# A change to a kernel

A Trainium2 kernel in raw Bass. Each change is traced through the code before it is run; then its result is given, and at the end why.

## The inputs

The reference program's inputs, by name, type and shape:

~~~text
x: float32 [64, 32, 512]
ctx_1024: float32 [64, 257, 512]
mask_Bx1x1xS2_fk0: float32 [64, 1, 1, 257]
L0_xattn_Wq: float32 [512, 512]
L0_xattn_bq: float32 [512]
L0_xattn_Wk: float32 [512, 512]
L0_xattn_bk: float32 [512]
L0_xattn_Wv: float32 [512, 512]
L0_xattn_bv: float32 [512]
L0_xattn_Wo: float32 [512, 512]
L0_xattn_bo: float32 [512]
L0_attn_in_proj_w: float32 [512, 2048]
L0_attn_conv_w: float32 [1024, 1, 4]
L0_attn_conv_b: float32 [1024]
L0_attn_x_proj_w: float32 [1024, 33]
L0_attn_dt_w: float32 [1024]
L0_attn_dt_b: float32 [1024]
L0_attn_A_log: float32 [1024, 16]
L0_attn_D: float32 [1024]
L0_attn_out_proj_w: float32 [1024, 512]
L0_ffn_w1: float32 [2048, 512]
L0_ffn_b1: float32 [2048]
L0_ffn_w2: float32 [512, 2048]
L0_ffn_b2: float32 [512]
~~~

## The kernel

This version passes the check below. Parts that the changes do not touch are left out, as marked.

~~~python
from contextlib import ExitStack
import concourse.bass as bass
import numpy as np
from concourse import mybir
P = 128
ALU = mybir.AluOpType
ACT = mybir.ActivationFunctionType
AX = mybir.AxisListType
F32 = mybir.dt.float32
BF16 = mybir.dt.bfloat16
RMAX = bass.bass_isa.ReduceOp.max
B, S, D = 64, 32, 512
KEYS = 257
H, DEPTH = 16, 32
DI, NS, TAPS = 1024, 16, 4
FF = 2048
DC, IC, FC = D // P, DI // P, FF // P
BT = P // S
NT = B // BT
# ... lines 20 to 28 left out
def wait(engine, semaphore, value):
    if isinstance(value, int) and value <= 0:
        return
    engine.wait_ge(semaphore, value)
def perceiver_kernel(nc, x, ctx_kv, mask, Wq, bq, Wk, bk, Wv, bv, Wo, bo, Win, conv_w, conv_b, Wx,
# ... lines 34 to 44 left out
    with ExitStack() as ctx:
        def sem(name):
            return ctx.enter_context(nc.semaphore(name))
        bank = [ctx.enter_context(nc.psum_tensor(f"bank{i}", [P, 512], F32)) for i in range(8)]
        def keep(name, shape, dt=F32):
            return ctx.enter_context(nc.sbuf_tensor(name, shape, dt))
        idf = keep("idf", [P, P])
# ... lines 52 to 57 left out
        def sb(name, shape, dt=F32):
            taken[0] += -(-4 * int(np.prod(shape[1:])) // 32) * 32
            return first.enter_context(nc.sbuf_tensor(name, shape, dt))
        wq_sb = sb("wq_sb", [P, DC, D])
        wk_sb = sb("wk_sb", [P, DC, D])
        wv_sb = sb("wv_sb", [P, DC, D])
# ... lines 64 to 69 left out
        convw = sb("convw", [P, IC, TAPS])
        chan = sb("chan", [P, 4, IC])
        A_sb = sb("A_sb", [P, IC, NS])
        consts = sb("consts", [P, 4])
        x1 = sb("x1", [P, D])
# ... lines 75 to 77 left out
        xs = sb("xs", [P, IC, P])
        zs = sb("zs", [P, IC, P])
        dt = sb("dt", [P, IC, P])
        u = sb("u", [P, IC, P])
        bcd = sb("bcd", [2 * NS + 1, P])
        before_rows = taken[0]
        BC = sb("BC", [P, 2 * NS + 1, P])
        x2 = sb("x2", [P, D])
# ... lines 86 to 92 stand in the diff
        lastT = sb("lastT", [P, DC, B])
        KT = sb("KT", [P, DC, KEYS + 1])
        V = sb("V", [P, 2, D])
        maskb = sb("maskb", [P, KEYS])
        maskn = sb("maskn", [P, KEYS])
        Pr = sb("Pr", [P, DC, KEYS])
        PT = sb("PT", [P, 2, DC, P])
        Q = sb("Q", [P, HC, P])
        oT = sb("oT", [P, DC, P])
        soft = sb("soft", [P, 3, DC])
# ... lines 103 to 116 stand in the diff
        staging.enter_context(nc.sbuf_tensor("under", [P, before_mamba // 4], F32))
        wstage = [staging.enter_context(nc.sbuf_tensor("wstage0", [P, WORDS], F32))]
        staging.enter_context(nc.sbuf_tensor("between", [P, (before_rows - before_mamba) // 4 - WORDS], F32))
        wstage.append(staging.enter_context(nc.sbuf_tensor("wstage1", [P, WORDS], F32)))
        staging.close()
        second = ExitStack()
        def sc(name, shape, dt=F32):
            return second.enter_context(nc.sbuf_tensor(name, shape, dt))
# ... lines 125 to 128 left out
        w2qT = sc("w2qT", [P, FC, D], BF16)
        second.close()
        third = ExitStack()
        def sd(name, shape, dt=F32):
            return third.enter_context(nc.sbuf_tensor(name, shape, dt))
# ... lines 134 to 155 left out
        last_rows = sem("last_rows")
# ... lines 157 to 163 left out
        bias_stored = sem("bias_stored")
# ... lines 165 to 189 left out
        xnT_psum = sem("xnT_psum")
# ... lines 191 to 196 left out
        xn2T_psum = sem("xn2T_psum")
# ... lines 198 to 209 left out
        bc_loaded = [sem("b_loaded"), sem("c_loaded")]
        dt_step = sem("dt_step")
        dt_act = sem("dt_act")
# ... lines 213 to 218 stand in the diff
        y_ready = sem("y_ready")
        out_psum = sem("out_psum")
# ... lines 221 to 224 left out
        xn3T_psum = sem("xn3T_psum")
# ... lines 226 to 231 left out
        wq_stored = [sem(f"wq_stored{i}") for i in range(4)]
# ... lines 233 to 252 left out
        fmax_step = sem("fmax_step")
        o_ready = sem("o_ready")
# ... lines 255 to 265 stand in the diff
                        (3, "w"): ((3, 0), (3, 1)), (3, "e"): ((4, 0), (4, 1))}
        def schedule(part, engine):
# ... lines 268 to 281 left out
            def interval(ta, tm, to, more):
                here, front, back = ta is not None, tm is not None, to is not None
                for b in range(BT):
# ... lines 285 to 347 left out
                    if b == 2 and front:
                        part.mamba_softplus(tm)
                        part.mamba_gate(tm, keys)
# ... lines 351 to 353 left out
                    if b == 0 and front:
                        part.mamba_taps(tm)
                    if b == 1 and front:
                        part.mamba_silu(tm)
                        if not here:
                            part.weights_transpose(1)
                    place("p")
                    if b == 2 and front:
# ... lines 362 to 379 stand in the diff
                        part.mamba_out(to)
                    if following:
# ... lines 382 to 384 left out
                    if b == 2 and front:
                        part.gate_silu(tm)
# ... lines 387 to 392 stand in the diff
                    place("e")
                    if b == 3 and front:
                        part.mamba_keep(tm)
                    if b == 3 and back:
                        part.out_transpose(to, keys)
# ... lines 398 to 401 left out
            interval(2, 1, 0, True)
            with engine.Fori(3, NT - 1) as t:
# ... lines 404 to 410 stand in the diff
            def weights_prepare(self, b, name): pass
            def weights_load(self): pass
            def weights_transpose(self, i): pass
            def kv_transpose(self, g, rows): pass
            def kv_keys(self, g, b, ta, tm, to, more): pass
# ... lines 416 to 448 left out
            def mamba_dt(self, t): pass
            def mamba_skip(self, t): pass
            def decays(self, t, halves): pass
            def scans(self, t, steps): pass
            def mamba_gated(self, t): pass
# ... lines 454 to 458 left out
            def ffn_prefetch(self): pass
# ... lines 460 to 468 left out
        def weight_piece(w, i):
            if i < 2:
                return w[0][FF // 2 * i:FF // 2 * (i + 1), :].rearrange("(i p) d -> p i d", p=P)
            return w[1][D // 2 * (i - 2):D // 2 * (i - 1), :].rearrange("(j p) f -> p j f", p=P)
        def weight_rows(tile, i):
            return tile.rearrange("p (a b) -> p a b", b=D if i < 2 else FF)
        def grouped(w, c):
# ... lines 476 to 481 stand in the diff
        @block.sync
        def _(sp):
# ... lines 484 to 490 stand in the diff
                for i, v in enumerate((bq, bk)):
                    for m in range(DC):
# ... lines 493 to 495 left out
            class Loads(Part):
                def load_context(self, g):
                    wait(sp, ctxT_psum, 2 * g)
                    sp.dma_start(ctx_sb[:], ctx_kv[g, 0:KF, :].rearrange("(h p) d -> p h d", p=P)
# ... lines 500 to 502 left out
                def bias_table(self):
                    sp.wait_ge(bias_ready, 1)
                    sp.dma_start(bias_dram, bias_rows).then_inc(bias_stored, 16)
                    sp.wait_ge(bias_stored, 16)
# ... lines 507 to 518 left out
                def load_x(self, t):
                    wait(sp, xbo_ready, t)
                    wait(sp, ln_done[0], t)
                    sp.dma_start(x_sb[:], x_rows[tile_rows(t), :]).then_inc(x_loaded, 16)
                    if isinstance(t, int) and t == 0:
                        rest_of_setup()
                def mamba_bcd(self, t, keys):
                    for i in range(2):
                        wait(sp, bc_loaded[i], 16 * t)
# ... lines 528 to 530 left out
                    sp.wait_ge(bcd_stored, 16 * (t + 1))
                    apart(sp)
                    wait(sp, dt_step, 10 * t)
# ... lines 534 to 540 stand in the diff
                def out_sum(self, t):
                    sp.wait_ge(x2_ready, t + 1)
                    apart(sp)
                    sp.dma_start(x2_dram[tile_rows(t), :], x2[:]).then_inc(x2_stored, 16)
                def out_transpose(self, t, keys):
                    sp.wait_ge(xn3T_copied, t + 1)
                    apart(sp)
# ... lines 548 to 553 left out
                    if b == BT - 1 and name == "e":
                        store_weight_piece(3)
# ... lines 556 to 561 stand in the diff
                    sp.wait_ge(x1_ready, NT)
                    for i in range(4):
                        sp.wait_ge(wq_stored[i], 16)
# ... lines 565 to 573 left out
            def store_weight_piece(i):
                sp.wait_ge(w_quantised, 2 * (i + 1))
                sp.dma_start(weight_piece((w1q_dram, w2q_dram), i), weight_rows(hb_words, i)).then_inc(wq_stored[i], 16)
# ... lines 577 to 616 left out
        @block.tensor
        def _(pe):
# ... lines 619 to 630 stand in the diff
            pe.wait_ge(last_vT_ready, 1)
            class Products(Part):
                def kv_transpose(self, g, rows):
                    wait(pe, v_copied, 2 * g)
                    wait(pe, xnT_copied, 1 if isinstance(g, int) and g == 1 else rows)
                    pe.wait_ge(ctx_loaded, 16 * (g + 1))
                    for i in range(2):
                        for c in (2 * i, 2 * i + 1):
                            for h in range(2):
                                at = (c % 2) * KF + h * P
                                last = pe.transpose(bank[i][:, at:at + P], ctx_sb[:, h, c * P:(c + 1) * P], idf[:])
                        last.then_inc(ctxT_psum, 1)
                def kv_keys(self, g, b, ta, tm, to, more):
                    wait(pe, k_copied, DC * g)
                    for j in range(2):
                        if b == 0 and j == 0 and to is not None:
                            wait(pe, xn3T_copied, to)
                        if b == 0 and j == 1:
                            wait(pe, x1_ready, ta)
                        if b == 1 and tm is not None:
                            pe.wait_ge(xpad_ready, 2 * tm + j + 1)
                        if b == 2 and j == 0 and tm is not None:
                            pe.wait_ge(bcd_copied, tm + 1)
                        if b == 3 and tm is not None:
                            pe.wait_ge(zs_ready, 2 * tm + j + 1)
# ... lines 656 to 671 left out
                def scores(self, g, t, b, to):
# ... lines 673 to 680 left out
                    if b == 3 and to is not None:
                        pe.wait_ge(x2_ready, to + 1)
                    apart(pe)
                    for j in range(HC):
                        for m in range(DC):
                            rows = slice(m * DEPTH, (m + 1) * DEPTH)
# ... lines 687 to 705 left out
                def bias_table(self):
                    pe.wait_ge(wo_loaded, 16)
                    for m in range(DC):
                        last = pe.matmul(bank[5][0:B, :], last_vT[:, m, :], wo_sb[:, m, :], start=(m == 0),
# ... lines 710 to 716 left out
                    last.then_inc(wo_psum, 1)
                def q_transpose(self, t):
# ... lines 719 to 725 stand in the diff
                        pe.wait_ge(k_copied, DC)
                        pe.wait_ge(wq_scaled, DC + 1)
                    if not (isinstance(t, int) and t < 2):
# ... lines 729 to 735 left out
                def mamba_transpose(self, t, keys):
                    if isinstance(t, int) and t == 0:
                        pe.wait_ge(w_loaded, 16 * OTHER_DMAS)
                    pe.wait_ge(ln_done[1], t + 1)
                    wait(pe, k_copied, keys - DC // 2)
# ... lines 741 to 747 stand in the diff
                        for c in range(DC):
                            n = (4 * q + e) * P
# ... lines 750 to 773 left out
                def mamba_out(self, t):
# ... lines 775 to 777 left out
                    for c in range(IC):
                        last = pe.matmul(bank[5][:], zs[:, c, :], wout_sb[:, c, :], start=(c == 0), stop=(c == IC - 1))
# ... lines 780 to 792 left out
                def out_transpose(self, t, keys):
                    pe.wait_ge(ln_done[2], t + 1)
# ... lines 795 to 801 stand in the diff
            with pe.Fori(0, NT * P // TB) as i:
                pe.wait_ge(xq_step, 2 * i + 2)
# ... lines 804 to 818 left out
        def _(act):
# ... lines 820 to 823 left out
            class Functions(Part):
# ... lines 825 to 839 left out
                def keys_copy(self, g, j):
                    wait(act, qk_psum, DC * g)
                    act.wait_ge(k_psum, 2 * g + j + 1)
                    for m in (2 * j, 2 * j + 1):
                        act.activation(KT[:, m, 0:KF], bank[6 + j][:, (m % 2) * KF:(m % 2 + 1) * KF],
                                       ACT.Identity, bias=bqkv[:, 1, m:m + 1]).then_inc(k_copied, 1)
# ... lines 846 to 849 left out
                def ln_q(self, t):
                    if isinstance(t, int) and t == 0:
                        act.wait_ge(early_loaded, 16 * EARLY_DMAS)
                        act.activation(A_sb[:], A_sb[:], ACT.Exp).then_inc(setup_act, 1)
                def q_transpose(self, t):
                    act.wait_ge(xnT_psum, t + 1)
                    wait(act, q_psum, t)
                    act.copy(xnT[:].rearrange("p c q -> p (c q)"), bank[0][:]).then_inc(xnT_copied, 1)
                def softmax(self, g):
                    for m in range(DC):
# ... lines 860 to 878 stand in the diff
                    for j in range(HC):
                        last = act.activation(Q[:, j, :], bank[7][:, j * P:(j + 1) * P], ACT.Identity,
# ... lines 881 to 886 left out
                def weigh_values(self, g, t, b):
# ... lines 888 to 890 left out
                    for j in range(HC):
                        rows = slice(j * DEPTH, (j + 1) * DEPTH)
                        act.copy(oT[rows, :, b * S:(b + 1) * S],
# ... lines 894 to 900 left out
                def mamba_transpose(self, t, keys):
                    if isinstance(t, int) and t == 0:
                        act.wait_ge(w_loaded, 16 * OTHER_DMAS)
                    act.wait_ge(xn2T_psum, t + 1)
# ... lines 905 to 912 left out
                def mamba_taps(self, t):
                    if isinstance(t, int) and t == 0:
                        act.wait_ge(w_quantised, 8)
                    wait(act, u_ready, 2 * t)
                    wait(act, bcd_psum, t)
                    act.wait_ge(xpad_ready, 2 * t + 2)
                    for c in range(IC):
                        act.activation(xs[:, c, :].rearrange("p (b s) -> p b s", s=S),
                                       xpad[:, c * BT:(c + 1) * BT, TAPS - 1:], ACT.Identity,
                                       scale=convw[:, c, TAPS - 1:TAPS], bias=chan[:, 0, c:c + 1]
                                       ).then_inc(tap_done, 1)
                def mamba_silu(self, t):
                    act.wait_ge(conv_done, (TAPS - 1) * IC * (t + 1))
                    act.activation(xs[:], xs[:], ACT.Silu).then_inc(xs_ready, 1)
                    act.preload_act_table_set("natural_log_exp_and_others")
                def mamba_bcd(self, t, keys):
                    act.wait_ge(bcd_psum, t + 1)
                    wait(act, bcd_stored, 16 * t)
                    act.copy(bcd[:], bank[6][0:2 * NS + 1, 0:P]).then_inc(bcd_copied, 1)
# ... lines 932 to 938 left out
                def mamba_softplus(self, t):
# ... lines 940 to 942 left out
                    act.activation(soft_tmp, soft_tmp, ACT.Exp, scale=-1.0).then_inc(dt_act, 1)
                    act.wait_ge(dt_act, 4 * t + 2)
                    for half in (slice(0, IC // 2), slice(IC // 2, IC)):
                        act.activation(soft_tmp[:, half, :], soft_tmp[:, half, :], ACT.Ln, bias=1.0).then_inc(dt_act, 1)
                def mamba_skip(self, t):
                    wait(act, y_ready, t)
                    act.wait_ge(xs_ready, t + 1)
                    for c in range(IC):
                        last = act.mul(xD[:, c, :], xs[:, c, :], chan[:, 3, c:c + 1])
                    last.then_inc(xsD_ready, 1)
                def decays(self, t, halves):
                    first = isinstance(t, int) and t == 0
                    for c, half in halves:
# ... lines 956 to 964 stand in the diff
                                dt[:, c, :].rearrange("p (b s) -> p b s", s=S)[:, :, 1:],
                                ACT.Exp, scale=A_sb[:, c, n:n + 1])
                        if half == 1:
                            last.then_inc(dA_ready, 1)
                def out_transpose(self, t, keys):
                    act.wait_ge(xn3T_psum, t + 1)
                    if not (isinstance(t, int) and t == 0):
# ... lines 972 to 979 left out
            with act.Fori(0, NT * P // TB) as i:
                for f in range(FC):
                    act.wait_ge(h_psum, FC * i + f + 1)
                    act.activation(h_sb[:, f, bass.ds(i * TB, TB)], bank[f % 8][:], ACT.Relu,
                                   scale=fs[:, 5, f:f + 1], bias=fs[:, 7, f:f + 1]).then_inc(h_ready, 1)
            act.wait_ge(f_scaled, 2)
            act.wait_ge(h_ready, 8 + FC * (NT * P // TB))
            with act.Fori(0, NT // 2) as i:
                for r in range(2):
                    blk = h_sb[:, :, tile_rows(2 * i + r)]
                    act.activation(blk, blk, ACT.Identity, scale=fg[:, 6:7], bias=fg[:, 7:8]).then_inc(hr_step, 1)
        @block.gpsimd
        def _(pool):
# ... lines 993 to 995 left out
            def rstd(i, t):
# ... lines 997 to 999 left out
                pool.tensor_scalar(stats[:, i, 8:9], stats[:, i, 7:8], LN_EPS, None, ALU.add).then_inc(ln_rstd[i], 1)
                pool.wait_ge(ln_rstd[i], 3 * t + 1)
                pool.tensor_tensor(stats[:, i, 9:10], stats[:, i, 8:9], consts[:, 0:1], ALU.pow).then_inc(ln_rstd[i], 1)
# ... lines 1003 to 1006 left out
            class Side(Part):
                def kv_keys(self, g, b, ta, tm, to, more):
                    wait(pool, scored, DC * g)
                    pool.wait_ge(mask_loaded, 16 * (g + 1))
                    apart(pool)
                    pool.tensor_scalar(maskn[:], maskb[:], -NEG, 1.0, ALU.mult, ALU.mult).then_inc(mask_scaled, 1)
                def ln_q(self, t):
                    rstd(0, t)
                def residual(self, t):
                    pool.wait_ge(x_loaded, 16 * (t + 1))
                    wait(pool, x1_ready, t)
                    if isinstance(t, int) and t == 0:
                        pool.tensor_copy(xbo[:], x_sb[:]).then_inc(xbo_ready, 1)
                    else:
                        pool.wait_ge(bias_loaded, 16 * BT * (t + 1))
                        apart(pool)
# ... lines 1023 to 1028 stand in the diff
                    pool.memset(xpad[:, :, 0:TAPS - 1], 0.0).then_inc(xpad_zeroed, 1)
                def out_norm(self, t):
                    rstd(2, t)
                    pool.wait_ge(ln_rstd[2], 3 * t + 3)
                    wait(pool, max_step, 2 * t)
                    apart(pool)
# ... lines 1035 to 1040 stand in the diff
                    apart(pool)
                    pool.tensor_copy(x2[:], x1[:]).then_inc(x1_kept, 1)
            schedule(Side(), pool)
# ... lines 1044 to 1048 left out
            with pool.Fori(0, NT // 4) as i:
                for q in range(4):
                    pool.wait_ge(x2_loaded[q], 16 * (i + 1))
                    pool.tensor_tensor(x2r[:, q, :], x2r[:, q, :], brow, ALU.add).then_inc(xb_ready, 1)
        @block.vector
# ... lines 1054 to 1060 stand in the diff
            dve.wait_ge(kv_loaded, 16 * KV_DMAS)
            dve.tensor_copy(KT[:, :, KF:KEYS], bqkv[:, 1, :].unsqueeze(2)).then_inc(kcol_ready, 1)
            dve.wait_ge(last_psum, 1)
            dve.tensor_tensor(last_vT, bank[2][:, 0:DC * B].rearrange("p (m b) -> p m b", b=B),
                              bqkv[:, 2, :].unsqueeze(2).broadcast_to([P, DC, B]), ALU.add).then_inc(last_vT_ready, 1)
            def layernorm_statistics(i, t, rows):
                dve.bn_stats(stats[:, i, 0:6], rows).then_inc(ln_stat[i], 1)
                wait(dve, ln_rstd[i], 3 * t)
                dve.wait_ge(ln_stat[i], 2 * t + 1)
                apart(dve)
                dve.bn_aggr(stats[:, i, 6:8], stats[:, i, 0:6]).then_inc(ln_stat[i], 1)
            steps = [0]
            def step(instruction):
                steps[0] += 1
                instruction.then_inc(fstep, 1)
                dve.wait_ge(fstep, steps[0])
            class Elementwise(Part):
# ... lines 1078 to 1094 left out
                def weights_scale(self, i):
# ... lines 1096 to 1100 left out
                    rows = weight_rows(wstage[i % 2][:], i)
                    for k in range(n):
                        at = n * (i % 2) + k
                        dve.tensor_scalar(rows[:, k, :], rows[:, k, :], fs[:, row + 1, at:at + 1], ROUND,
                                          ALU.mult, ALU.add).then_inc(w_scaled, 1)
                def weights_round(self, i, half):
                    if half == 0:
                        dve.wait_ge(w_scaled, (FC // 2, FC, FC + DC // 2, FC + DC)[i])
                        if i > 0:
                            dve.wait_ge(wq_stored[i - 1], 16)
# ... lines 1111 to 1118 left out
                def ln_q_rows(self, t):
                    if isinstance(t, int) and t == 0:
# ... lines 1121 to 1124 left out
                        dve.tensor_scalar(bqkv[:, 0, :], bqkv[:, 0, :], -QSCALE, None, ALU.mult).then_inc(wq_scaled, 1)
                        dve.wait_ge(wq_scaled, DC + 1)
                        dve.wait_ge(setup_act, 1)
                        dve.tensor_scalar(A_sb[:], A_sb[:], -1.0, None, ALU.mult).then_inc(setup_own, 1)
                        dve.wait_ge(setup_own, 2)
                def score_pass(self, g, m):
                    dve.wait_ge(qk_psum, DC * g + m + 1)
                    apart(dve)
                    dve.tensor_tensor_reduce(Pr[:, m, :], bank[2 + m][:, 0:KEYS], maskn[:], 1.0, HIGHEST,
                                             ALU.add, ALU.min, soft[:, 0, m:m + 1]).then_inc(scored, 1)
# ... lines 1135 to 1143 left out
                def x1_write(self, t):
# ... lines 1145 to 1148 left out
                    if isinstance(t, int) and t == 0:
                        dve.tensor_tensor(x1[:], bank[7][:], xbo[:], ALU.add).then_inc(x1_part, 1)
                        dve.wait_ge(x1_part, 1)
                        dve.wait_ge(bias_loaded, 16 * BT)
                        dve.tensor_tensor(x1[:], x1[:], bo_sb[:], ALU.add).then_inc(x1_ready, 1)
                    else:
                        dve.tensor_tensor(x1[:], bank[7][:], xbo[:], ALU.add).then_inc(x1_ready, 1)
                def bias_table(self):
                    dve.wait_ge(bias_psum, 1)
                    dve.wait_ge(early_loaded, 16 * EARLY_DMAS)
                    dve.tensor_tensor(bias_rows, bank[5][0:B, :], bo_sb[0:B, :], ALU.add).then_inc(bias_ready, 1)
                def mamba_norm(self, t):
                    dve.wait_ge(x1_ready, t + 1)
                    if isinstance(t, int) and t == 0:
                        dve.wait_ge(bias_stored, 16)
                        dve.wait_ge(w_loaded, 16 * OTHER_DMAS)
                    layernorm_statistics(1, t, x1[:])
                def mamba_conv(self, t):
                    dve.wait_ge(xpad_zeroed, t + 1)
                    for half in range(2):
                        for k in range(1, TAPS):
                            for c in range(4 * half, 4 * half + 4):
# ... lines 1171 to 1173 left out
                                if k == 1:
                                    dve.wait_ge(tap_done, IC * t + c + 1)
                                else:
                                    dve.wait_ge(conv_done, (TAPS - 1) * (IC * t + 4 * half) + 4 * (k - 2) + c % 4 + 1)
                                dve.scalar_tensor_tensor(acc, src, tap, acc, ALU.mult, ALU.add).then_inc(conv_done, 1)
                def mamba_steps(self, t):
                    dve.wait_ge(dtrow_loaded, 16 * (t + 1))
                    wait(dve, dA_ready, IC * t)
                    for c in range(IC):
                        dve.tensor_scalar(dt[:, c, :], BC[:, 2 * NS, :], chan[:, 1, c:c + 1], chan[:, 2, c:c + 1],
                                          ALU.mult, ALU.add).then_inc(dt_step, 1)
                def mamba_dt(self, t):
                    for i, half in enumerate((slice(0, IC // 2), slice(IC // 2, IC))):
                        dve.wait_ge(dt_act, 4 * t + 3 + i)
                        dve.scalar_tensor_tensor(dt[:, half, :], dt[:, half, :], 0.0, soft_tmp[:, half, :],
                                                 ALU.max, ALU.add).then_inc(dt_step, 1)
                    for i, half in enumerate((slice(0, IC // 2), slice(IC // 2, IC))):
                        dve.wait_ge(dt_step, 10 * t + 9 + i)
# ... lines 1192 to 1228 stand in the diff
                    dve.wait_ge(xsD_ready, t + 1)
                    dve.tensor_tensor(u[:], u[:], xD[:], ALU.add).then_inc(y_step, 1)
                    dve.wait_ge(y_step, t + 1)
                    dve.wait_ge(zs_ready, 2 * (t + 1))
                    dve.tensor_tensor(zs[:], u[:], zs[:], ALU.mult).then_inc(y_ready, 1)
                def out_sum(self, t):
# ... lines 1235 to 1237 left out
                    apart(dve)
                    dve.tensor_tensor_reduce(x2[:], bank[5][:], x2[:], 1.0, LOWEST, ALU.add, ALU.max,
                                             stats[:, 2, 11:12]).then_inc(x2_ready, 1)
                def out_norm(self, t):
                    dve.wait_ge(x2_ready, t + 1)
                    layernorm_statistics(2, t, x2[:])
# ... lines 1244 to 1256 left out
            dve.tensor_tensor(fs[:, 7, :], fs[:, 7, :], fs[:, 5, :], ALU.mult).then_inc(f_scaled, 1)
            def quantise_block(i):
                dve.wait_ge(xb_loaded, 16 * (i + 1))
                dve.tensor_scalar(xblk[:], xblk[:], fg[:, 2:3], ROUND, ALU.mult, ALU.add).then_inc(xq_step, 1)
# ... lines 1261 to 1285 left out
            def result_rows(j, q, stored):
# ... lines 1287 to 1289 left out
                dve.tensor_tensor(orow[:, r, :], bank[r][:], srow, ALU.mult).then_inc(row_step, 1)
                dve.wait_ge(row_step, j + 3)
                dve.wait_ge(xb_ready, j + 1)
                dve.tensor_tensor(orow[:, r, :], orow[:, r, :], x2r[:, q, :], ALU.add).then_inc(o_ready, 1)
# ... lines 1294 to 1296 left out
            dve.tensor_scalar(srow, srow, fg[:, 5:6], None, ALU.mult).then_inc(row_prep, 1)
# ... lines 1298 to 1300 left out
            dve.tensor_tensor(brow, brow, orow[:, 0, :], ALU.mult).then_inc(row_prep, 1)
            dve.wait_ge(row_prep, 3)
            dve.tensor_scalar(brow, brow, ROUND, ROUND, ALU.add, ALU.subtract).then_inc(row_prep, 1)
            dve.wait_ge(row_prep, 4)
            dve.tensor_tensor(brow, brow, srow, ALU.mult).then_inc(row_prep, 1)
# ... lines 1306 to 1320 left out
def kernel(**inputs):
# ... lines 1322 to 1330 left out
    for name, a in given:
        arrays[f"in_{name}_dram"] = a
        args.append(nc.dram_tensor(f"in_{name}_dram", a.shape, _mybir.dt.from_np(a.dtype), kind="ExternalInput").ap())
    args.append(nc.dram_tensor("out_0_dram", (B, S, D), _mybir.dt.float32, kind="ExternalOutput").ap())
# ... lines 1335 to 1337 left out
~~~

## The check

Each version is built for the chip and then run in the instruction-level simulator with its race detector on. The run must end, and the outputs must be finite and agree with the reference within bounds. A version can fail by a data race, a semaphore race, a deadlock, NaN or inf, wrong values, a read of memory that it has not written, or a refusal by the build. The simulator fills memory that was never written with NaN and refuses most reads of bytes that still belong to an earlier tile. The race detector takes semaphore waits and drains, with what follows from them, as order. Queue order serves between TensorE's matmuls and transposes, except in the row-tile case below; on another engine it does not order a compute instruction's write after an earlier compute instruction's read, whatever the distance. It also counts as data races, when nothing orders them, two engines on one PSUM bank and 32-partition quadrant, reads included; two matmuls from different row tiles of one tiling mode into one bank and quadrant; and two Pool instructions in which different Q7 cores both read or both write the same 16 partitions, the cores being counted from each operand's start partition. A wait on an engine's compute instruction covers its earlier compute instructions. Most reads of SBUF or PSUM bytes last written under another tensor's name are refused, padding included.

## Change 1, to the kernel above

~~~diff
--- before.py
+++ after.py
@@ -86,7 +86,7 @@
         xpad_flat = sb("xpad", [P, IC * BT * (S + TAPS - 1)])
         xD = sb("xD", [P, IC, P])
         stats = sb("stats", [P, 3, 12])
-        ln_out = sb("ln_out", [P, 3, D])
+        ln_out = sb("ln_out", [P, D])
         before_attention = taken[0]
         ctx_sb = sb("ctx_sb", [P, 2, D])
         ctxT = sb("ctxT", [P, DC, KF])
@@ -103,14 +103,13 @@
         x_sb = sb("x_sb", [P, D])
         xbo = sb("xbo", [P, D])
         xnT = sb("xnT", [P, DC, P])
-        sb("apart", [P, 800])
         dA = sb("dA", [P, 2, NS * BT, S])
-        hb = sb("hb", [P, NS, P])
+        hb = sb("hb", [P, 2, NS, P])
         xpad = xpad_flat[:].rearrange("p (e s) -> p e s", s=S + TAPS - 1)
         soft_tmp = xpad_flat[:, 0:IC * P].rearrange("p (c q) -> p c q", q=P)
-        last_vT = ln_out[:, 2, 0:DC * B].rearrange("p (m b) -> p m b", b=B)
-        bias_rows = ln_out[0:B, 1, :]
-        hb_words = hb[:].rearrange("p n q -> p (n q)").bitcast(BF16)
+        last_vT = x1[:, 0:DC * B].rearrange("p (m b) -> p m b", b=B)
+        bias_rows = x2[0:B, :]
+        hb_words = hb[:, 0].rearrange("p n q -> p (n q)").bitcast(BF16)
         first.close()
         staging = ExitStack()
         WORDS = 4 * IC * P
@@ -213,6 +212,7 @@
         u_ready = sem("u_ready")
         dA_ready = sem("dA_ready")
         scan_step = sem("scan_step")
+        hb_added = sem("hb_added")
         sum_step = sem("sum_step")
         xsD_ready = sem("xsD_ready")
         y_step = sem("y_step")
@@ -255,11 +255,16 @@
         x2_loaded = [sem(f"x2_loaded{q}") for q in range(4)]
         out_stored = [sem("out_stored0"), sem("out_stored1")]
         block = ctx.enter_context(nc.Block())
-        FINISH = {(0, "a"): range(14, 15), (0, "b"): range(15, 17), (0, "c"): range(17, 21), (0, "e"): range(21, 22),
-                  (1, "a"): range(22, 23), (1, "b"): range(23, 25), (1, "c"): range(25, 27), (1, "d"): range(27, 28),
-                  (2, "a"): range(28, 29), (2, "b"): range(29, 31), (2, "c"): range(31, 32)}
-        BEGIN = {(2, "w"): range(0, 1), (2, "d"): range(1, 2), (2, "e"): range(2, 4), (3, "a"): range(4, 5),
-                 (3, "b"): range(5, 7), (3, "c"): range(7, 9), (3, "d"): range(9, 11), (3, "e"): range(11, 14)}
+        CHAIN = [(0, 0), (0, 1), (0, 2)]
+        for c in range(1, IC):
+            CHAIN += [(c, 0), (c, 1), (c - 1, 3), (c, 2)]
+        CHAIN.append((IC - 1, 3))
+        DONE = {step: k + 1 for k, step in enumerate(CHAIN)}
+        FINISH = {(0, "a"): range(14, 15), (0, "b"): range(15, 16), (0, "c"): range(16, 20), (0, "e"): range(20, 22),
+                  (1, "a"): range(22, 23), (1, "b"): range(23, 24), (1, "c"): range(24, 26), (1, "d"): range(26, 27),
+                  (2, "a"): range(27, 28), (2, "b"): range(28, 31), (2, "w"): range(31, 32)}
+        BEGIN = {(2, "c"): range(0, 1), (2, "d"): range(1, 2), (2, "e"): range(2, 3), (3, "a"): range(3, 4),
+                 (3, "b"): range(4, 6), (3, "c"): range(6, 8), (3, "d"): range(8, 10), (3, "e"): range(10, 14)}
         FINISH_DECAYS = {(0, "t"): ((5, 0), (5, 1)), (0, "w"): ((6, 0),), (1, "m"): ((6, 1),),
                          (1, "w"): ((7, 0),), (1, "d"): ((7, 1),)}
         BEGIN_DECAYS = {(2, "p"): ((0, 0), (0, 1)), (2, "w"): ((1, 0), (1, 1)), (3, "m"): ((2, 0),), (3, "p"): ((2, 1),),
@@ -362,18 +367,18 @@
                         part.rows_load(tm, 1)
                     if following:
                         part.kv_values(g + 1, 0)
+                    if b == 2 and front:
+                        part.mamba_dt(tm)
                     place("c")
                     if b == 0 and front:
                         part.mamba_conv(tm)
-                    if b == 2 and back:
-                        part.mamba_gated(to)
-                    if b == 2 and front:
-                        part.mamba_dt(tm)
                     if here:
                         part.weigh_values(g, ta, b)
                     if b == 2 and here and not front:
                         part.bias_table()
                     place("w")
+                    if b == 2 and back:
+                        part.mamba_gated(to)
                     if b == 2 and front:
                         part.mamba_skip(tm)
                     if b == 2 and back:
@@ -387,6 +392,8 @@
                     place("d")
                     if b == 1 and front:
                         part.mamba_bcd(tm, keys)
+                    if b == 2 and back and not front:
+                        part.ffn_prefetch()
                     if b == 2 and back:
                         part.out_sum(to)
                         part.out_norm(to)
@@ -404,7 +411,6 @@
                 interval(t, t - 1, t - 2, True)
             interval(NT - 1, NT - 2, NT - 3, False)
             interval(None, NT - 1, NT - 2, False)
-            part.ffn_prefetch()
             interval(None, None, NT - 1, False)
         class Part:
             def load_context(self, g): pass
@@ -476,6 +482,10 @@
             return w[:, c, :].rearrange("p (j m d) -> p m j d", m=DC, d=DEPTH)
         def ungrouped(first, c):
             return wstage[1][:, first + c * D:first + (c + 1) * D].rearrange("p (m j d) -> p m j d", m=DC, d=DEPTH)
+        def tiles(n):
+            return min(n, NT) if isinstance(n, int) else n
+        def whole(t, c):
+            return isinstance(t, int) and t == NT - 1 and c == IC - 1
         def apart(engine):
             engine.sem_inc(passed, 1)
         KV_DMAS, EARLY_DMAS, OTHER_DMAS = 13, 3, 8
@@ -484,7 +494,7 @@
             with nc.allow_non_contiguous_dma(reason="small vectors, once"):
                 sp.dma_start(idf[:], ident_f).then_inc(kv_loaded, 16)
                 sp.dma_start(idb[:], ident_b).then_inc(kv_loaded, 16)
-                sp.dma_start(ln_out[0:B, 0, :], ctx_kv[:, KEYS - 1, :]).then_inc(last_rows, 16)
+                sp.dma_start(ln_out[0:B, :], ctx_kv[:, KEYS - 1, :]).then_inc(last_rows, 16)
                 sp.dma_start(wv_sb[:], Wv.rearrange("(c p) n -> p c n", p=P)).then_inc(kv_loaded, 16)
                 sp.dma_start(wstage[1][:, 0:DC * D].rearrange("p (c n) -> p c n", n=D),
                              Wk.rearrange("(c p) n -> p c n", p=P)).then_inc(kv_loaded, 16)
@@ -534,7 +544,7 @@
                     sp.dma_start(BC[:, 2 * NS, :], bcd_dram[2 * NS].partition_broadcast(P)).then_inc(dtrow_loaded, 16)
                 def rows_load(self, t, i):
                     if not (isinstance(t, int) and t == 0):
-                        sp.wait_ge(scan_step, 4 * IC * t - 3 + 2 * i)
+                        sp.wait_ge(scan_step, 4 * IC * (t - 1) + DONE[IC - 1, 2 * i])
                     apart(sp)
                     sp.dma_start(BC[:, NS * i:NS * (i + 1), :], bcd_dram[NS * i:NS * (i + 1)].partition_broadcast(P)
                                  ).then_inc(bc_loaded[i], 16)
@@ -556,6 +566,7 @@
                 def ffn_prefetch(self):
                     sp.wait_ge(wT_copied, 2 * FC)
                     sp.wait_ge(xn3_stored, 16 * (NT - 1))
+                    sp.wait_ge(scan_step, 4 * IC * (NT - 1) + DONE[IC - 1, 1])
                     sp.dma_start(xblk[:], xn3_dram[:, :, 0:TB]).then_inc(xb_loaded, 16)
                 def weights_load(self):
                     sp.wait_ge(wo_psum, NT)
@@ -619,12 +630,12 @@
             pe.wait_ge(kv_loaded, 16 * KV_DMAS)
             pe.wait_ge(last_rows, 16)
             for c in range(DC):
-                last = pe.transpose(bank[0][:, c * B:(c + 1) * B], ln_out[0:B, 0, c * P:(c + 1) * P], idf[0:B, 0:B])
+                last = pe.transpose(bank[0][:, c * B:(c + 1) * B], ln_out[0:B, c * P:(c + 1) * P], idf[0:B, 0:B])
             last.then_inc(lastT_psum, 1)
             pe.wait_ge(lastT_copied, 1)
             for m in range(DC):
                 for c in range(DC):
-                    last = pe.matmul(bank[2][:, m * B:(m + 1) * B], wv_sb[:, c, m * P:(m + 1) * P], hb[:, c, 0:B],
+                    last = pe.matmul(bank[2][:, m * B:(m + 1) * B], wv_sb[:, c, m * P:(m + 1) * P], hb[:, 0, c, 0:B],
                                      start=(c == 0), stop=(c == DC - 1))
             last.then_inc(last_psum, 1)
             pe.wait_ge(wk_grouped, DC)
@@ -719,7 +730,7 @@
                     pe.wait_ge(ln_done[0], t + 1)
                     pe.wait_ge(v_copied, 1 if isinstance(t, int) and t == 0 else 2 * BT * t - 1)
                     for c in range(DC):
-                        last = pe.transpose(bank[0][:, c * P:(c + 1) * P], ln_out[:, 0, c * P:(c + 1) * P], idf[:])
+                        last = pe.transpose(bank[0][:, c * P:(c + 1) * P], ln_out[:, c * P:(c + 1) * P], idf[:])
                     last.then_inc(xnT_psum, 1)
                 def q_product(self, t):
                     if isinstance(t, int) and t == 0:
@@ -741,7 +752,7 @@
                     if not (isinstance(t, int) and t < 2):
                         pe.wait_ge(xn3T_copied, t - 1)
                     for c in range(DC):
-                        last = pe.transpose(bank[6][:, c * P:(c + 1) * P], ln_out[:, 1, c * P:(c + 1) * P], idf[:])
+                        last = pe.transpose(bank[6][:, c * P:(c + 1) * P], ln_out[:, c * P:(c + 1) * P], idf[:])
                     last.then_inc(xn2T_psum, 1)
                 def in_product(self, q):
                     for e in range(4):
@@ -795,7 +806,7 @@
                     wait(pe, k_copied, keys)
                     pe.wait_ge(zs_ready, 2 * NT if isinstance(t, int) and t == NT - 1 else 2 * (t + 2))
                     for c in range(DC):
-                        last = pe.transpose(bank[6][:, c * P:(c + 1) * P], ln_out[:, 2, c * P:(c + 1) * P], idf[:])
+                        last = pe.transpose(bank[6][:, c * P:(c + 1) * P], ln_out[:, c * P:(c + 1) * P], idf[:])
                     last.then_inc(xn3T_psum, 1)
             schedule(Products(), pe)
             pe.wait_ge(xn3T_copied, NT)
@@ -860,19 +871,24 @@
                         act.wait_ge(scored, DC * g + m + 1)
                         act.activation(Pr[:, m, :], Pr[:, m, :], ACT.Exp, scale=-1.0, bias=soft[:, 0, m:m + 1],
                                        accum_out=soft[:, 1, m:m + 1]).then_inc(exp_done, 1)
-                def layernorm_rows(self, i, t, rows, used):
+                def layernorm_rows(self, i, t, rows):
                     act.wait_ge(ln_rstd[i], 3 * (t + 1))
-                    wait(act, used, t)
-                    act.activation(ln_out[:, i, :], rows, ACT.Identity, scale=stats[:, i, 9:10],
+                    act.activation(ln_out[:], rows, ACT.Identity, scale=stats[:, i, 9:10],
                                    bias=stats[:, i, 10:11]).then_inc(ln_done[i], 1)
                 def ln_q_rows(self, t):
-                    self.layernorm_rows(0, t, x_sb[:], xnT_psum)
+                    wait(act, xn2T_psum, t - 1)
+                    self.layernorm_rows(0, t, x_sb[:])
                 def mamba_rows(self, t):
                     if isinstance(t, int) and t == 0:
                         act.wait_ge(bias_stored, 16)
-                    self.layernorm_rows(1, t, x1[:], xn2T_psum)
+                    wait(act, xnT_psum, tiles(t + 2))
+                    wait(act, xn3T_psum, t - 1)
+                    self.layernorm_rows(1, t, x1[:])
                 def out_rows(self, t):
-                    self.layernorm_rows(2, t, x2[:], xn3T_psum)
+                    wait(act, xnT_psum, tiles(t + 4))
+                    wait(act, xn2T_psum, tiles(t + 2))
+                    wait(act, xn3T_psum, t)
+                    self.layernorm_rows(2, t, x2[:])
                 def q_spread(self, t):
                     act.wait_ge(q_psum, t + 1)
                     wait(act, qk_psum, DC * BT * t)
@@ -956,9 +972,9 @@
                         if half == 0:
                             act.wait_ge(dt_step, 10 * t + (9 if c < IC // 2 else 10))
                             if c >= 2:
-                                act.wait_ge(scan_step, 4 * IC * t + 4 * (c - 2) + 2)
+                                act.wait_ge(scan_step, 4 * IC * t + DONE[c - 2, 1])
                             elif not first:
-                                act.wait_ge(scan_step, 4 * IC * t - 6 + 4 * c)
+                                act.wait_ge(scan_step, 4 * IC * (t - 1) + DONE[IC - 2 + c, 1])
                         for n in range(NS // 2 * half, NS // 2 * (half + 1)):
                             last = act.activation(
                                 dA[:, c % 2, n * BT:(n + 1) * BT, 1:],
@@ -1023,6 +1039,14 @@
                         pool.tensor_tensor(xbo[:], x_sb[:], bo_sb[:], ALU.add).then_inc(xbo_ready, 1)
                 def mamba_norm(self, t):
                     rstd(1, t)
+                def scans(self, t, steps):
+                    for k in steps:
+                        c, op = CHAIN[k]
+                        if op == 2 and not whole(t, c):
+                            pool.wait_ge(scan_step, 4 * IC * t + k + 1)
+                            apart(pool)
+                            pool.dma_start(hb[:, c % 2, 0:NS // 2, :], hb[:, c % 2, NS // 2:NS, :], accum_op=ALU.add
+                                           ).then_inc(hb_added, 16)
                 def mamba_pad(self, t):
                     wait(pool, dt_step, 10 * t)
                     apart(pool)
@@ -1035,6 +1059,8 @@
                     pool.tensor_scalar(xmax[:, 1:2], stats[:, 2, 11:12], stats[:, 2, 9:10], stats[:, 2, 10:11],
                                        ALU.mult, ALU.add).then_inc(max_step, 1)
                 def mamba_keep(self, t):
+                    if isinstance(t, int) and t == 0:
+                        pool.wait_ge(bias_stored, 16)
                     wait(pool, x2_stored, 16 * t)
                     wait(pool, ln_done[2], t)
                     pool.wait_ge(x1_ready, t + 1)
@@ -1054,7 +1080,7 @@
         def _(dve):
             dve.memset(xmax[:, 0:1], LOWEST).then_inc(setup_own, 1)
             dve.wait_ge(lastT_psum, 1)
-            dve.tensor_copy(hb[:, 0:DC, 0:B], bank[0][:, 0:DC * B].rearrange("p (c b) -> p c b", b=B)
+            dve.tensor_copy(hb[:, 0, 0:DC, 0:B], bank[0][:, 0:DC * B].rearrange("p (c b) -> p c b", b=B)
                             ).then_inc(lastT_copied, 1)
             dve.tensor_scalar(lastT[:], bank[0][:, 0:DC * B].rearrange("p (c b) -> p c b", b=B), -1.0, None, ALU.mult
                               ).then_inc(lastT_negated, 1)
@@ -1192,37 +1218,45 @@
                         dve.wait_ge(xs_ready, t + 1)
                         dve.tensor_tensor(u[:, half, :], dt[:, half, :], xs[:, half, :], ALU.mult).then_inc(u_ready, 1)
                 def scans(self, t, steps):
-                    flat = hb[:].rearrange("p n q -> p (n q)")
                     for k in steps:
-                        c = k // 4
-                        if k == 0:
-                            dve.wait_ge(u_ready, 2 * (t + 1))
-                            dve.wait_ge(bc_loaded[0], 16 * (t + 1))
-                            if isinstance(t, int) and t == 0:
-                                dve.wait_ge(wq_stored[3], 16)
-                        else:
-                            dve.wait_ge(scan_step, 4 * IC * t + k)
-                        if k % 4 == 0:
-                            ins = dve.tensor_tensor(hb[:], u[:, c, :].unsqueeze(1).broadcast_to([P, NS, P]),
+                        c, op = CHAIN[k]
+                        tile = hb[:, c % 2]
+                        flat = tile.rearrange("p n q -> p (n q)")
+                        if op == 0:
+                            if c == 0:
+                                dve.wait_ge(u_ready, 2 * (t + 1))
+                                dve.wait_ge(bc_loaded[0], 16 * (t + 1))
+                                if isinstance(t, int) and t == 0:
+                                    dve.wait_ge(wq_stored[3], 16)
+                            if c >= 2:
+                                dve.wait_ge(scan_step, 4 * IC * t + DONE[c - 2, 3])
+                            elif not (isinstance(t, int) and t == 0):
+                                dve.wait_ge(scan_step, 4 * IC * (t - 1) + DONE[IC - 2 + c, 3])
+                            ins = dve.tensor_tensor(tile, u[:, c, :].unsqueeze(1).broadcast_to([P, NS, P]),
                                                     BC[:, 0:NS, :], ALU.mult)
-                        elif k % 4 == 1:
+                        elif op == 1:
+                            dve.wait_ge(scan_step, 4 * IC * t + DONE[c, 0])
                             dve.wait_ge(dA_ready, IC * t + c + 1)
                             ins = dve.tensor_tensor_scan(flat, dA[:, c % 2].rearrange("p n s -> p (n s)"), flat, 0.0,
                                                          ALU.mult, ALU.add)
-                        elif k % 4 == 2:
-                            if k == 2:
+                        elif op == 2:
+                            dve.wait_ge(scan_step, 4 * IC * t + DONE[c, 1])
+                            if c == 0:
                                 dve.wait_ge(bc_loaded[1], 16 * (t + 1))
-                            ins = dve.tensor_tensor(hb[:], hb[:], BC[:, NS:2 * NS, :], ALU.mult)
+                            ins = dve.tensor_tensor(tile, tile, BC[:, NS:2 * NS, :], ALU.mult)
                         else:
-                            n = NS // 2
-                            for level in range(3):
-                                if level:
-                                    dve.wait_ge(sum_step, 3 * (IC * t + c) + level)
-                                dve.tensor_tensor(hb[:, 0:n, :], hb[:, 0:n, :], hb[:, n:2 * n, :], ALU.add
+                            dve.wait_ge(scan_step, 4 * IC * t + DONE[c, 2])
+                            if not whole(t, c):
+                                dve.wait_ge(hb_added, 16 * (IC * t + c + 1))
+                            n = NS // 2 if whole(t, c) else NS // 4
+                            done = 2 * (IC * t + c)
+                            while n > 1:
+                                dve.tensor_tensor(tile[:, 0:n, :], tile[:, 0:n, :], tile[:, n:2 * n, :], ALU.add
                                                   ).then_inc(sum_step, 1)
+                                done += 1
+                                dve.wait_ge(sum_step, done)
                                 n //= 2
-                            dve.wait_ge(sum_step, 3 * (IC * t + c + 1))
-                            ins = dve.tensor_tensor(u[:, c, :], hb[:, 0, :], hb[:, 1, :], ALU.add)
+                            ins = dve.tensor_tensor(u[:, c, :], tile[:, 0, :], tile[:, 1, :], ALU.add)
                         ins.then_inc(scan_step, 1)
                 def mamba_gated(self, t):
                     dve.wait_ge(scan_step, 4 * IC * (t + 1))
~~~

### Trace

1. The hunks in order.
- `ln_out` goes from [P,3,D] to [P,D]. The 800-word `apart` pad goes, `hb` gains a second slot, `last_vT` moves into `x1`, and `bias_rows` into `x2`.
- New semaphore `hb_added`.
- New `CHAIN`/`DONE`, `FINISH` and `BEGIN` ranges.
- In `interval`, `mamba_dt(tm)` moves before `place("c")`, and `mamba_gated(to)` moves after `place("w")`.
- `ffn_prefetch` moves into the last interval, with a new scan wait.
- New helpers `tiles` and `whole`.
- Index changes for `ln_out` in SP and PE.
- `rows_load` and `decays` wait through `DONE`.
- ACT `layernorm_rows` waits are rewritten.
- Pool gains an accumulating DMA within `hb`, and a `bias_stored` wait in `mamba_keep`.
- DVE `scans` is rewritten.

2. Space. `ln_out` gives back 4096 bytes and `apart` 3200; `hb` takes 8192 more. Net growth is 896 bytes. The total cannot be formed, because allocations are left out.

3. `CHAIN` by hand. Index 0 (0,0), 1 (0,1), 2 (0,2), 3 (1,0), 4 (1,1), 5 (0,3), 6 (1,2). The last are 27 (7,0), 28 (7,1), 29 (6,3), 30 (7,2), 31 (7,3). So DONE[7,0]=28, DONE[7,1]=29, DONE[6,3]=30, DONE[7,2]=31, DONE[7,3]=32. The total is 32 = 4*IC, as `mamba_gated` expects.

4. `rows_load`: i=0 waits 28, the last read of the B rows by (7,0). i=1 waits 31, the last read of the C rows by (7,2). Both match. `decays` waits DONE[c-2,1], the scan that read that `dA` slot; for c=0,1 it uses (6,1) and (7,1) of the tile before. Matches.

5. Could single `ln_out` be overwritten before PE reads it? In interval T, `mamba_rows(T-1)` waits `xnT_psum` T+1 and `xn3T_psum` T-2. `ln_q_rows(T+1)` waits `xn2T_psum` T. `out_rows(T-2)` waits `xnT_psum` T+2, `xn2T_psum` T and `xn3T_psum` T-2. This is a rotation in which each writer waits for the previous reader. For T=2, `out_rows(0)` waits 4, meaning tile 3 is transposed. `q_transpose(3)` waits `v_copied` 23, reached by `kv_values(11, 0)` at b=2, so no cycle shows. The tail is capped by `tiles`. For `ln_q_rows(1)` the wait is nothing, and the cover is ACT's own `act.wait_ge(xnT_psum, t + 1)` in `q_transpose(0)`. The exact call places are left out.

6. `last_vT` in `x1`: DVE writes it and PE reads it in `bias_table`. DVE's `bias_table` has `dve.wait_ge(bias_psum, 1)`, PE work after those reads. The name stays `x1`, and the write of `x1` for tile 0 adds `bank[7]` later. `bias_rows` in `x2`: Pool overwrites it in `mamba_keep(0)` behind `pool.wait_ge(bias_stored, 16)`. Closed by that line.

7. The accumulating DMA: Pool waits `scan_step` k+1, reads planes 8 to 15 and adds into 0 to 7 of the same slot. The Trainium skill's page on DMA bandwidth and descriptors ties accumulation to the GpSimd-issued path, which this is. Do two transfers share `hb_added` in flight? (c+1,2) follows (c,3) in `CHAIN`, and (c,3) waits `hb_added` 16*(IC*t+c+1). One is in flight at a time within a tile. Then the levels are 4 and 2 plus a final add: 2 `sum_step` per channel. For the whole case n=8, 4, 2 gives 3, and it comes last, so the count does not disturb others.

8. `ffn_prefetch` is called only with back and not front, which is interval(None, None, NT-1). It waits for DONE[7,1] of the last tile, so any `dA` bytes under `xblk` have been read. The base of `xblk` is left out.

9. Now the moved calls. `FINISH` belongs to `to` and `BEGIN` to `tm`: (0,0) needs `u_ready` 2*(t+1) from `mamba_dt(tm)`, and `mamba_gated(to)` needs all 32 steps. The old order at b=2 was `place("c")` with step 31 of `to`, `mamba_gated(to)`, `mamba_dt(tm)`, then `place("w")` with step 0 of `tm`. The new order is `mamba_dt(tm)`, `place("c")` with step 0 of `tm`, `place("w")` with step 31 of `to`, then `mamba_gated(to)`.

10. Where do the sums of `to` live? `ins = dve.tensor_tensor(u[:, c, :], tile[:, 0, :], tile[:, 1, :], ALU.add)` puts them in `u`. `mamba_dt(tm)` runs `dve.tensor_tensor(u[:, half, :], dt[:, half, :], xs[:, half, :], ALU.mult)` over both halves, all eight channels. In interval(2, 1, 0), `mamba_dt(1)` therefore replaces tile 0's channels 0 to 6 before `mamba_gated(0)` reads `u[:]`. There is only one `u`. Step 31 of tile 0 then writes channel 7 over tile 1's input. Finite but wrong data is certain if the run ends.

11. Is the same place also unordered? Count `scan_step` in interval 2. Tile 0 steps 0 to 30 give 31. Step 0 of tile 1 at (2,"c") gives 32. Step 31 of tile 0 at (2,"w") gives 33. `mamba_gated(0)` waits `scan_step` 4*IC*1 = 32, which tile 1's step 0 already satisfies. The next wait, `xsD_ready`, is ACT's. The `sum_step` waits inside step 31 cover only its halving adds, not the final add into `u[:, 7, :]`.

12. So `dve.tensor_tensor(u[:], u[:], xD[:], ALU.add)` reads and writes `u[:, 7, :]` right behind the final add with no wait on its completion. The Trainium skill's page on VectorE perf modes says the drain does not make a same-engine read after write safe without a semaphore. Could the DVE's wait pass only later? The value is 32 once tile 1's step 0 completes, before the final add's own increment, so it does not cover that add.

13. Does `mamba_dt`'s overwrite itself race? Its `u` writes follow waits on `dt_step` 10t+9 and 10t+10, DVE increments issued after index 29, so they cover (6,3) and (7,0). That part is ordered, merely wrong. Slot 0 for tile 1's step 0 waits DONE[6,3]=30, also ordered.

14. Weighing. Two faults arise from one reorder: `u` is clobbered (wrong values, seen only at the final comparison), and `mamba_gated(0)` is released by tile 1's increment while tile 0's last add into `u` is unordered. The second is reported during the run, in the first interval that has both `tm` and `to`. The forecast is a data race on `u`, with wrong values behind it.

Verdict before the run: it fails with a data race (chance of passing: 3 in 100).

### Result

The version failed with a data race.

~~~text
RaceCondition: Single-core race (core 0)
READ(u) without proper synchronization with prior op WRITE(u) which is DVE instruction #287, but this READ is only synchronized with DVE instructions through #286.
Prior Instruction I-7070 : DVE TensorTensor wait:S[sum_step]>=16 out=[dt.float32@u_set+896:[[1024, 128], [1, 128]]] in=[dt.float32@hb_set+2048:[[4096, 128], [1, 128]], dt.float32@hb_set+2176:[[4096, 128], [1, 128]]] op=AluOpType.add  update:S[scan_step]++1
Current Instruction I-7073 : DVE TensorTensor wait:S[xsD_ready]>=1 out=[dt.float32@u_set:[[1024, 128], [1, 1024]]] in=[dt.float32@u_set:[[1024, 128], [1, 1024]], dt.float32@xD_set:[[1024, 128], [1, 1024]]] op=AluOpType.add  update:S[y_step]++1
~~~

## Trying a fix

Steps 10 to 12 hold: `u_set+896` is channel 7, `sum_step`>=16 precedes tile 0's final add, #287, and `y_step` marks the read in `mamba_gated(0)`, synchronised only through #286. The repair must finish and gate `to` before `mamba_dt(tm)` refills `u` and step 0 increments `scan_step`.

~~~diff
--- before.py
+++ after.py
@@ -263,6 +263,6 @@
         FINISH = {(0, "a"): range(14, 15), (0, "b"): range(15, 16), (0, "c"): range(16, 20), (0, "e"): range(20, 22),
                   (1, "a"): range(22, 23), (1, "b"): range(23, 24), (1, "c"): range(24, 26), (1, "d"): range(26, 27),
-                  (2, "a"): range(27, 28), (2, "b"): range(28, 31), (2, "w"): range(31, 32)}
-        BEGIN = {(2, "c"): range(0, 1), (2, "d"): range(1, 2), (2, "e"): range(2, 3), (3, "a"): range(3, 4),
+                  (2, "a"): range(27, 28), (2, "b"): range(28, 31), (2, "c"): range(31, 32)}
+        BEGIN = {(2, "w"): range(0, 1), (2, "d"): range(1, 2), (2, "e"): range(2, 3), (3, "a"): range(3, 4),
                  (3, "b"): range(4, 6), (3, "c"): range(6, 8), (3, "d"): range(8, 10), (3, "e"): range(10, 14)}
         FINISH_DECAYS = {(0, "t"): ((5, 0), (5, 1)), (0, "w"): ((6, 0),), (1, "m"): ((6, 1),),
@@ -368,9 +368,11 @@
                     if following:
                         part.kv_values(g + 1, 0)
-                    if b == 2 and front:
-                        part.mamba_dt(tm)
                     place("c")
                     if b == 0 and front:
                         part.mamba_conv(tm)
+                    if b == 2 and back:
+                        part.mamba_gated(to)
+                    if b == 2 and front:
+                        part.mamba_dt(tm)
                     if here:
                         part.weigh_values(g, ta, b)
@@ -378,6 +380,4 @@
                         part.bias_table()
                     place("w")
-                    if b == 2 and back:
-                        part.mamba_gated(to)
                     if b == 2 and front:
                         part.mamba_skip(tm)
~~~

With step 31 at (2, "c") and step 0 at (2, "w"), count 32 can come only from the final add, and `u` is gated before its refill. Pool issues the last accumulation at (2, "b"), so the earlier wait on `hb_added` should not deadlock. Risks left are the rotation through the single `ln_out`, whose call places are left out, and `xblk` over memory still used in the last interval. The restored order passed before, which weighs for a pass. Chance of passing: 76 in 100.

The patched version passed the check.

The pass bears out the cause and the count: the data race is gone, and no second fault shows in the check (not run on a chip). The patch cures the fault. It takes back the placing of `mamba_dt(tm)` and step 0 between the issue of the last accumulating DMA and step 31, and keeps two `hb` slots, that DMA and the single `ln_out`. The three edits were run only together, so none is proven alone. No other place to mend shows.

## Why change 1 failed

The deciding rule comes from the check, and the VectorE page supports it: queue order on DVE does not order a read after a write, so in the check the read needs a wait or a drain that covers the writer. A count on a shared semaphore covers the writer only while no later tile's increment can stand in for the writer's own.

Before the change, step 31 of `to` stood in "c" and step 0 of `tm` in "w", with `mamba_gated(to)` and then `mamba_dt(tm)` between them. That order protected both the count and the contents of the single `u`.

A chip would be harmed by the overwrite whatever the timing, as the code settles: tile 0's sums for channels 0 to 6 are replaced before they are read (not run). Whether the raced read alone would return stale data is open, since channel 7 is read last.

The trace in hindsight. Steps 9 to 12 decided it and hold: the swapped order, the wait that the wrong tile's increment meets, and the `sum_step` waits that miss the final add.

The wrong values of step 10 follow from the code but were not run. The patched version does not have that fault, because `mamba_gated(to)` again precedes `mamba_dt(tm)`.

Steps 5 and 6 rested partly on left-out lines: the call places of the `ln_out` writers, and the increment behind `bias_psum`. Steps 2 and 8 left the space total and the base of `xblk` open. The pass closes these for the check only.

To carry over. When a software-pipelined schedule moves one tile's first step ahead of the previous tile's last step on a shared counter, recount which increment meets each end-of-tile wait. Check too that the single buffer holding the old tile's results is read before the new tile's inputs are written into it.
